# Moving the one-hot transposes from the tensor engine and PSUM bank 4 to DMA transposes issued by the sync engine

A Trainium2 kernel in raw Bass, reviewed for correctness before it was run.

## The reference

~~~python
import numpy as np
import jax
import jax.numpy as jnp
def _softmax(x, axis=-1):
    return jax.nn.softmax(x, axis=axis)
def _gelu(x):
    return jax.nn.gelu(x, approximate=True)
def _silu(x):
    return jax.nn.silu(x)
def _sigmoid(x):
    return jax.nn.sigmoid(x)
def _layernorm(x, axis=-1, eps=1e-5):
    m = jnp.mean(x, axis=axis, keepdims=True)
    v = jnp.var(x, axis=axis, keepdims=True)
    return (x - m) / jnp.sqrt(v + eps)
def _scatter_add(tgt, idx, src, axis=0):
    return tgt.at[idx].add(src)
def _segment_sum(src, seg, n):
    return jax.ops.segment_sum(src, seg, n)
kernel_name = 'mk_conv_preact_d2_conv_nchw256_746050'
def setup_inputs(seed: int = 0):
    np.random.seed(seed)
    _w = jnp.asarray
    def _rec_inputs():
        import jax
        import jax.numpy as jnp
        _gk = jax.random.key(seed)
        x = -0.000125 + 0.9999 * jax.random.normal(jax.random.fold_in(_gk, 1), (8, 256, 128, 128), jnp.float32)
        return x
    x = _rec_inputs()
    def _L0_conv_setup():
        import jax, jax.numpy as jnp
        import numpy as np
        FC, FH, FW, CS = (8, 2, 2, 8)
        key = jax.random.key(seed)
        ks = jax.random.split(key, 6)
        n, c, h, w = (8, 256, 128, 128)
        hd = 256
        return {'x': jax.random.normal(ks[0], (n, c, h, w), dtype=jnp.float32), 'Wp': jax.random.normal(ks[1], (2 * hd, c), dtype=jnp.float32) * 0.05, 'bp': jax.random.normal(ks[2], (2 * hd,), dtype=jnp.float32) * 0.05, 'Wm': jax.random.normal(ks[3], (c, hd), dtype=jnp.float32) * 0.05, 'bm': jax.random.normal(ks[4], (c,), dtype=jnp.float32) * 0.05, 'alpha': jnp.ones((1,), jnp.float32), 'beta': jnp.zeros((1,), jnp.float32)}
    _L0_conv_all = _L0_conv_setup()
    _L0_conv_in = {k: v for k, v in _L0_conv_all.items() if k in ('Wp', 'bp', 'Wm', 'bm', 'alpha', 'beta', )}
    del _L0_conv_all
    def _L1_conv_setup():
        import jax, jax.numpy as jnp
        import numpy as np
        import math
        DCT_H = 64
        DCT_W = 64
        CHANNEL = 256
        REDUCTION = 16
        def _dct_basis(L, POS):
            f = np.arange(L)[:, None].astype(np.float64)
            p = np.arange(POS)[None, :].astype(np.float64)
            b = np.cos(np.pi * f * (p + 0.5) / POS) / math.sqrt(POS)
            b[1:] *= math.sqrt(2.0)
            return b
        def _dct_filters(h, w):
            L = h
            bh = _dct_basis(L, h)
            bw = _dct_basis(L, w)
            filt = np.einsum('lh,lw->lhw', bh, bw)
            return jnp.asarray(filt, dtype=jnp.float32)
        key = jax.random.key(seed)
        k1, k2, k3 = jax.random.split(key, 3)
        N, C, H, W = (32, CHANNEL, DCT_H, DCT_W)
        Cr = C // REDUCTION
        x = jax.random.normal(k1, (N, C, H, W), dtype=jnp.float32)
        w1 = jax.random.normal(k2, (Cr, C), dtype=jnp.float32) * (1.0 / math.sqrt(C))
        w2 = jax.random.normal(k3, (C, Cr), dtype=jnp.float32) * (1.0 / math.sqrt(Cr))
        return {'x': x, 'w1': w1, 'w2': w2}
    _L1_conv_all = _L1_conv_setup()
    _L1_conv_in = {k: v for k, v in _L1_conv_all.items() if k in ('w1', 'w2', )}
    del _L1_conv_all
    return {
        "x": x,
        "L0_conv_Wp": _L0_conv_in["Wp"],
        "L0_conv_bp": _L0_conv_in["bp"],
        "L0_conv_Wm": _L0_conv_in["Wm"],
        "L0_conv_bm": _L0_conv_in["bm"],
        "L0_conv_alpha": _L0_conv_in["alpha"],
        "L0_conv_beta": _L0_conv_in["beta"],
        "L1_conv_w1": _L1_conv_in["w1"],
        "L1_conv_w2": _L1_conv_in["w2"],
    }
def reference(x, L0_conv_Wp, L0_conv_bp, L0_conv_Wm, L0_conv_bm, L0_conv_alpha, L0_conv_beta, L1_conv_w1, L1_conv_w2):
    import jax
    import jax.numpy as jnp
    def _L0_conv_ref(x, Wp, bp, Wm, bm, alpha, beta):
        import jax, jax.numpy as jnp
        import numpy as np
        FC, FH, FW, CS = (8, 2, 2, 8)
        fc, fh, fw, cs = (FC, FH, FW, CS)
        n, c, h, w = x.shape
        sh, sw = (h // fh, w // fw)
        m, l, s = (n * fc * fh * fw, sh * sw, cs * cs)
        y = jnp.einsum('nchw,dc->ndhw', x, Wp) + bp[None, :, None, None]
        sc = y.shape[1] // fc
        y = y.reshape(n, fc, sc, fh, sh, fw, sw).transpose(0, 1, 3, 5, 2, 4, 6)
        y = y.reshape(m, sc, sh, sw)
        center = y.reshape(m, sc, cs, sh // cs, cs, sw // cs).mean(axis=(3, 5))
        xf = y.reshape(m, sc, l).transpose(0, 2, 1)
        cf = center.reshape(m, sc, s).transpose(0, 2, 1)
        scv = sc // 2
        x_point, x_value = (xf[..., :scv], xf[..., scv:])
        c_point, c_value = (cf[..., :scv], cf[..., scv:])
        nx = x_point / jnp.maximum(jnp.linalg.norm(x_point, axis=2, keepdims=True), 1e-12)
        nc = c_point / jnp.maximum(jnp.linalg.norm(c_point, axis=2, keepdims=True), 1e-12)
        sim = jnp.einsum('mlc,msc->mls', nx, nc)
        sim = jax.nn.sigmoid(alpha * sim + beta)
        max_v = sim.max(axis=2)
        max_i = sim.argmax(axis=2)
        idx = (max_i + s * jnp.arange(m)[:, None]).reshape(-1)
        mv = max_v.reshape(-1)
        xv = x_value.reshape(m * l, scv)
        cv = c_value.reshape(m * s, scv)
        cat_x = jnp.concatenate([xv, jnp.ones((m * l, 1), y.dtype)], axis=1)
        cat_c = jnp.concatenate([cv, jnp.ones((m * s, 1), y.dtype)], axis=1)
        agg = cat_c.at[idx].add(mv[:, None] * cat_x)
        agg = agg[:, :-1] / agg[:, -1:]
        disp = mv[:, None] * agg[idx]
        disp = disp.reshape(n, fc, fh, fw, sh, sw, scv).transpose(0, 1, 6, 2, 4, 3, 5)
        disp = disp.reshape(n, fc * scv, h, w)
        out = jnp.einsum('nchw,dc->ndhw', disp, Wm) + bm[None, :, None, None]
        return out
    def _L1_conv_ref(x, w1, w2):
        import jax, jax.numpy as jnp
        import numpy as np
        import math
        DCT_H = 64
        DCT_W = 64
        CHANNEL = 256
        REDUCTION = 16
        def _dct_basis(L, POS):
            f = np.arange(L)[:, None].astype(np.float64)
            p = np.arange(POS)[None, :].astype(np.float64)
            b = np.cos(np.pi * f * (p + 0.5) / POS) / math.sqrt(POS)
            b[1:] *= math.sqrt(2.0)
            return b
        def _dct_filters(h, w):
            L = h
            bh = _dct_basis(L, h)
            bw = _dct_basis(L, w)
            filt = np.einsum('lh,lw->lhw', bh, bw)
            return jnp.asarray(filt, dtype=jnp.float32)
        N, C, H, W = x.shape
        filt = _dct_filters(H, W)
        freq = jnp.einsum('nchw,lhw->ncl', x, filt)
        y = jnp.mean(freq, axis=2)
        h = jax.nn.relu(y @ w1.T)
        s = jax.nn.sigmoid(h @ w2.T)
        return x * s[:, :, None, None]
    def _gn(v, G=32, eps=1e-5):
        B_, C_, H_, W_ = v.shape
        g = v.reshape(B_, G, C_ // G, H_, W_)
        m = jnp.mean(g, axis=(2, 3, 4), keepdims=True)
        s = jnp.var(g, axis=(2, 3, 4), keepdims=True)
        return ((g - m) / jnp.sqrt(s + eps)).reshape(v.shape)
    def _ln_c(v, eps=1e-6):
        m = jnp.mean(v, axis=1, keepdims=True)
        s = jnp.var(v, axis=1, keepdims=True)
        return (v - m) / jnp.sqrt(s + eps)
    def _ln_t(v, eps=1e-5):
        m = jnp.mean(v, axis=-1, keepdims=True)
        s = jnp.var(v, axis=-1, keepdims=True)
        return (v - m) / jnp.sqrt(s + eps)
    def _to_tokens(v):
        B_, C_, H_, W_ = v.shape
        return v.reshape(B_, C_, H_ * W_).transpose(0, 2, 1)
    def _from_tokens(t, like):
        B_, C_, H_, W_ = like.shape
        return t.transpose(0, 2, 1).reshape(B_, C_, H_, W_)
    x = x + _L0_conv_ref(_gn(x), L0_conv_Wp, L0_conv_bp, L0_conv_Wm, L0_conv_bm, L0_conv_alpha, L0_conv_beta)
    x = x + _L1_conv_ref(_gn(x), L1_conv_w1, L1_conv_w2)
    return x
_drawn_inputs = setup_inputs
def setup_inputs(seed=0):
    import zlib
    import numpy as np
    out = dict(_drawn_inputs(seed))
    spreads = {}
    factors = {'L1_conv_w1': 4.734, 'L1_conv_w2': 4.346}
    for name, (base, spread) in spreads.items():
        noise = np.random.default_rng([zlib.crc32(name.encode()), seed]).standard_normal(out[name].shape)
        drawn = base * np.exp(spread * noise) if base else spread * noise
        out[name] = jnp.asarray(drawn.astype(out[name].dtype))
    for name, factor in factors.items():
        out[name] = (out[name] * factor).astype(out[name].dtype)
    return out
~~~

## The kernel before

This version passed the check below.

Parts that the change does not touch are left out, as marked.

~~~python
from contextlib import ExitStack
import concourse.bass as bass
from concourse import mybir
F32 = mybir.dt.float32
F32R = mybir.dt.float32r
BF16 = mybir.dt.bfloat16
ALU = mybir.AluOpType
ACT = mybir.ActivationFunctionType
AX = mybir.AxisListType
P = 128
HEADS = 8
CH = 32
CENTRES = 64
CS = 8
EPS = 1e-5
NORM2_MIN = 1e-24
LN_SCALE = 2.0 ** 20
LN2 = 0.6931471805599453
GATHER = 21
MIX = 22
ADD = 23
AHEAD = 4
SLOTS = 32
CENTRE_LEAD = 8
HOTS = 18
CHUNKS = 4
SIGS = 24
def upto(index, each=1):
    return max(0, each * (index + 1))
def cluster_block(nc, x, wp_t, bp_col, bv_diag, wm_t, bm_col, alpha, beta, w1_t, w2_t, first_centre, out):
    N, C, H, W = x.shape
    K = C // P
    RH, RW = H // 2, W // 2
    ROWS = 4
    PX = ROWS * RW
    TILES = PX // P
    GROUPS = RH // ROWS
    PER = 4 * GROUPS
    NG = N * PER
    KT = HEADS // 2
    HS = HEADS * CENTRES
    M = HEADS * CH // P
    HPM = HEADS // M
    AGG = 2 * (CH + 1)
    HIDDEN = w1_t.shape[1]
    BANDS = H // ROWS
    UNITS = K * BANDS
    BLOCKS = H // CS
    STEPS = NG + ADD + 8
# ... lines 50 to 52 left out
    tmp = nc.dram_tensor("mixed", (NG, P, K * PX), F32, kind="Internal").ap()
# ... lines 54 to 74 left out
    with ctx:
        def sb(name, shape, dt=F32):
            return ctx.enter_context(nc.sbuf_tensor(name, shape, dt))
        def sem(name):
            return ctx.enter_context(nc.semaphore(name))
# ... lines 80 to 112 left out
        aggf = sb("aggf", [P, KT, CH])
        den = sb("den", [P, KT, 1])
        chunk = sb("chunk", [P, CHUNKS, ROWS * W])
        pool4 = sb("pool4", [P, K, BANDS, BLOCKS])
# ... lines 117 to 122 left out
        cn2 = pl[:, :, :].rearrange("p k s -> p (k s)")
        cvd = sb("cvd", [P, 2, 4, KT, CH])
        bvd0 = sb("bvd0", [P, KT, CH])
        bvd = sb("bvd", [P, 2, KT, CH])
        bpf = sb("bpf", [P, 2, M])
        st1 = sb("st1", [P, M, 2 * GROUPS, 6])
# ... lines 129 to 133 left out
        ident = sb("ident", [P, P])
        identb = sb("identb", [P, P], BF16)
        gsum = sb("gsum", [P, P])
        hsum = sb("hsum", [P, HPM, CH])
# ... lines 138 to 150 left out
        var2, rstd2, log2, tm2 = (small[:, c:c + 2] for c in (24, 26, 28, 30))
        trace, gate_in, gate_sum = small[:, 32:34], small[:, 34:36], small[:, 38:40]
        hidden = small[0:HIDDEN, 36:37]
        gate_by_rstd, tmp2 = small[:, 42:44], small[:, 48:50]
        mean1, square1, pair = small[:, 50:52], small[:, 52:54], small[:, 56:60].rearrange("p (m e) -> p m e", e=2)
        scale = [small[:, 60 + 4 * b:62 + 4 * b] for b in range(2)]
        offset = [small[:, 62 + 4 * b:64 + 4 * b] for b in range(2)]
        bank = [ctx.enter_context(nc.psum_tensor(f"bank{i}", [P, 512], F32)) for i in range(8)]
        y_ps = bank[0][:, :].rearrange("p (m f) -> p m f", m=M)
        n_ps = bank[0]
        s_ps = [bank[1], bank[2]]
        v_ps = bank[3][:, :].rearrange("p (t h c) -> p t h c", t=TILES, h=HEADS)
        t_ps = bank[4][:, :].bitcast(BF16).rearrange("p (k f) -> p k f", k=KT)
        a_ps = bank[5][:, 0:KT * AGG].rearrange("p (k c) -> p k c", k=KT)
        g_ps = bank[6]
        d_ps = bank[6][:, :].rearrange("p (m f) -> p m f", m=M)
        o_ps = bank[7][:, :].rearrange("p (m f) -> p m f", m=M)
        f_ps = bank[4]
        s_const = sem("const_loaded")
        s_zero = sem("cleared")
        s_ident = sem("identity_ready")
        s_wm = sem("mix_weights_high")
        s_wml = sem("mix_weights_low")
        s_x = sems("x_loaded", 8)
        s_chunk = sems("chunk_loaded", CHUNKS)
# ... lines 176 to 182 left out
        s_sq = sem("y_squared")
        s_sim = sems("similar", TILES)
        s_rk = sem("ranked")
        s_hot = sems("one_hot", TILES)
        s_v = sem("values")
        s_vs = sem("values_scaled")
        s_n2 = sem("norms")
        s_nc = sem("norms_guarded")
        s_rn = sem("norms_inverted")
        s_z = sem("argument")
        s_ez = sem("exponential")
        s_mv = sem("similarity")
        s_t = sem("transposed")
        s_te = sem("transposed_kept")
        s_v1 = sem("values_part1")
        s_r1 = sem("values_rest1")
        s_v2 = sem("values_part2")
        s_v3 = sem("values_part3")
        s_agg = sem("aggregated")
        s_tread = sem("aggregate_read")
        s_tab = sem("table_ready")
        s_g = sem("gathered")
        s_d = sem("weighted")
        s_dt = sem("weighted_transposed")
        s_dh = sem("weighted_high")
# ... lines 208 to 221 left out
        s_f = sem("chain_projected")
        s_fr = sem("chain_read")
        s_var = sem("variance")
        s_rstd = sem("rstd_estimated")
# ... lines 226 to 242 left out
        fold_links, gate_links = (2, 6, 7, 8, 9), (2, 4, 5)
        order, step_of = {}, {}
        for at in range(len(fold_links)):
            order["fold", 0, at], step_of["fold", 0, at] = len(order) + 1, -1
        for i in range(STEPS):
            for n, link in fold_at(i):
                if link in fold_links:
                    at = fold_links.index(link)
                    order["fold", n, at], step_of["fold", n, at] = len(order) + 1, i
            for n, link in gate_at(i):
                if link in gate_links:
                    at = gate_links.index(link)
                    order["gate", n, at], step_of["gate", n, at] = len(order) + 1, i
        def used_until(i):
            return max(order[use] for use in order if step_of[use] <= i)
        @block.sync
        def _(sp):
            for dst, src in ((bp_s, bp_col), (bm_s, bm_col), (alpha_s, alpha), (beta_s, beta), (s0_s, first_centre),
                             (bvd0[:, :, :], bv_diag), (w1s[:, :, :], w1_t.rearrange("(k p) r -> p k r", p=P)),
                             (w2s[:, :], w2_t), (ws[:, :, 0:C], wm_t.rearrange("(k p) d -> p k d", p=P)),
                             (wraw[:, :, :], wp_t.rearrange("(k p) d -> p k d", p=P))):
                sp.dma_start(dst, src).then_inc(s_const, 16)
            def load_chunk(u):
                n, c = u // UNITS, u % UNITS
                k, b = c % K, c // K
                sp.wait_ge(s_squared, upto(u - CHUNKS))
                sp.dma_start(chunk[:, u % CHUNKS], xb[n, :, k, b * ROWS * W:(b + 1) * ROWS * W]
                             ).then_inc(s_chunk[u % CHUNKS], 16)
            def load_x(G):
                n, fh, fw, g = place(G)
                row, col = fh * RH + g * ROWS, fw * RW
                sp.wait_ge(s_x[G % 8], upto(G // 8 - 1, 16 * K))
                if G >= SLOTS:
                    sp.wait_ge(s_tmp[(G - SLOTS) % 4], upto((G - SLOTS) // 4, 16))
                    sp.wait_ge(s_bn, upto(G - SLOTS))
                for k in range(K):
                    sp.dma_start(xr[:, G % SLOTS, k].rearrange("p (a b) -> p a b", b=RW),
                                 xf[n, :, k, row:row + ROWS, col:col + RW]).then_inc(s_x[G % 8], 16)
            def store_mixed(J):
                sp.wait_ge(s_res, upto(J))
                sp.wait_ge(s_tmp[J % 4], upto(J // 4 - 1, 16))
                sp.dma_start(tmp[J], xr[:, J % SLOTS].rearrange("p k f -> p (k f)")).then_inc(s_tmp[J % 4], 16)
            def band_groups(n, b):
                fh, g = b // GROUPS, b % GROUPS
                first = n * PER + fh * 2 * GROUPS + g
                return first, first + GROUPS
            def load_band(q, n, b, before):
                sp.wait_ge(s_out[q % 2], upto(before // 2, 16 * 2 * K))
                for f, G in enumerate(band_groups(n, b)):
                    sp.wait_ge(s_tmp[G % 4], upto(G // 4, 16))
                    sp.dma_start(fin[:, q % 2, f].rearrange("p k f -> p (k f)"), tmp[G]).then_inc(s_fin[q % 2], 16)
            def store_band(q, n, b, halves):
                for f in range(2):
                    for k in range(K):
                        sp.dma_start(of[n, :, k, b * ROWS:(b + 1) * ROWS, f * RW:(f + 1) * RW],
                                     halves[f][:, k].rearrange("p (r c) -> p r c", c=RW)).then_inc(s_out[q % 2], 16)
            for u in range(CHUNKS):
                load_chunk(u)
            for G in range(AHEAD):
                load_x(G)
            for u in range(CHUNKS, min(N * UNITS, UNITS + CHUNKS)):
                load_chunk(u)
            for i in range(STEPS):
                if AHEAD <= i + AHEAD < NG:
                    load_x(i + AHEAD)
                if on(i - ADD) and i - ADD < NG - 2 * GROUPS:
                    store_mixed(i - ADD)
                for n, b in scale_at(i + 2):
                    load_band(n * BANDS + b, n, b, n * BANDS + b - 2)
                for n, c in units_at(i - 2):
                    if n * UNITS + c + CHUNKS < N * UNITS:
                        load_chunk(n * UNITS + c + CHUNKS)
                for n, b in scale_at(i - 1):
                    u = n * BANDS + b
                    sp.wait_ge(s_scaled, upto(u))
                    store_band(u, n, b, [fin[:, u % 2, f] for f in range(2)])
            n, half = N - 1, BANDS // 2
            for j in range(2):
                load_band(n * BANDS + half + j, n, j, n * BANDS - 2 + j)
            for j in range(BANDS):
                q = n * BANDS + j
                for s in s_last:
                    sp.wait_ge(s, upto(j))
                if j < half:
                    store_band(q, n, half + j, [xr[:, j], xr[:, j + GROUPS]])
# ... lines 328 to 331 left out
            for e in range(2):
                sp.wait_ge(s_out[e], upto(N * half - 1, 16 * 2 * K))
        @block.gpsimd
        def _(pool):
            pool.memset(ident[:, :], 0.0)
            pool.memset(identb[:, :], 0.0)
            pool.memset(gsum[:, :], 1.0 / 8)
            pool.memset(hsum[:, :, :], 1.0)
            pool.drain()
            pool.affine_select(out=ident[:, :], in_=ident[:, :], compare_op=ALU.not_equal, fill=1.0, base=0,
                               pattern=[[-1, P]], channel_multiplier=1)
            pool.affine_select(out=identb[:, :], in_=identb[:, :], compare_op=ALU.not_equal, fill=1.0, base=0,
                               pattern=[[-1, P]], channel_multiplier=1)
            gs = gsum[:, :].rearrange("p (j e) -> p j e", e=8)
# ... lines 346 to 355 left out
            def read(kind, n, link):
                pool.wait_ge(s_fr, upto(order[kind, n, link] - 1))
            def weights_low(n, half):
                d = slice(half * C, half * C + C)
# ... lines 360 to 429 left out
            def table_mean(R):
# ... lines 431 to 437 left out
                pool.tensor_tensor(aggf[:, :, :], aggf[:, :, :], bvd[:, n % 2], ALU.add)
                pool.wait_ge(s_g, upto((R - 1) * GROUPS - 1))
                table_part(R, 0)
                pool.drain()
# ... lines 442 to 501 left out
            for i in range(STEPS):
                G0, G2, G3, J1 = i, i - 2, i - 3, i - GATHER
                if on(G3):
                    pool.wait_ge(s_v2, upto(G3))
                    pool.tensor_tensor(vpart[:, 2], vals[:, G3 % 2], vpart[:, 1], ALU.subtract).then_inc(s_v3, 1)
                for n, link in fold_at(i):
                    if link == 0:
# ... lines 509 to 532 left out
                R = (i - 19) // GROUPS
                if (i - 19) % GROUPS == 0 and 0 <= R < 4 * N:
                    table_mean(R)
                R = (i - 20) // GROUPS
                if (i - 20) % GROUPS == 0 and 0 <= R < 4 * N:
                    table_rest(R)
                R = (i - 1 + CENTRE_LEAD) // GROUPS
# ... lines 540 to 559 left out
                if on(J1):
                    pool.wait_ge(s_dh, upto(J1))
                    pool.wait_ge(s_o, upto(J1 - 1))
                    pool.tensor_tensor(dl[:, :, :], dsq[:, :, :], dh[:, :, :].bitcast(F32),
                                       ALU.subtract).then_inc(s_dl, 1)
        @block.scalar
        def _(act):
# ... lines 567 to 569 left out
            nc.scalar.activation(lnn[:, 0:1], s0_s, ACT.Ln, scale=0.0, bias=lnbias)
            nc.scalar.activation(wmh[:, :, :], ws[:, :, 0:C], ACT.Copy).then_inc(s_wm, 1)
            def square_chunk(n, c):
                k, b, u = c % K, c // K, n * UNITS + c
# ... lines 574 to 581 left out
            def weights_high(n, half):
                d = slice(half * C, half * C + C)
                act.wait_ge(s_ws, upto(n))
                nc.scalar.activation(wph[:, :, d], ws[:, :, d], ACT.Copy).then_inc(s_wph, 1)
            def projected(kind, n, link):
                act.wait_ge(s_f, upto(order[kind, n, link] - 1))
            def channel_sums(n, k):
                act.wait_ge(s_squared, upto(n * UNITS + UNITS - 1))
# ... lines 590 to 604 left out
            def centres(n):
                projected("fold", n, 2)
                for m in range(M):
                    op = nc.scalar.activation(cen[:, m].rearrange("p r s -> p (r s)"), f_ps[:, m * 256:(m + 1) * 256],
                                              ACT.Identity, scale=1.0 / (CS * CS), bias=bpf[:, n % 2, m:m + 1])
                op.then_inc(s_fr, 1)
            def centre_values(n):
                projected("fold", n, 3)
                nc.scalar.activation(cvd[:, n % 2].rearrange("p r k c -> p (r k c)"), f_ps[:, :], ACT.Copy,
                                     scale=keep_mean).then_inc(s_fr, 1)
            def centre_norms(n):
                act.wait_ge(s_fr, upto(order["fold", n, 4] - 1))
                nc.scalar.activation(crs[:, :], cn2, ACT.Ln, scale=LN_SCALE)
                act.drain()
                nc.scalar.activation(crs[:, :], crs[:, :], ACT.Exp, scale=-0.5, bias=lnbias).then_inc(s_cni, 1)
            def centres_high(R):
                b, r = R % 2, R % 4
                act.wait_ge(s_cen, upto(R // 4))
                act.wait_ge(s_sim[TILES - 1], upto((R - 1) * GROUPS - 1))
                for h in range(HPM):
                    p, c = slice(CH * h, CH * h + CH), slice(h * CENTRES, (h + 1) * CENTRES)
# ... lines 626 to 638 left out
            def gate(n):
                projected("gate", n, 2)
                nc.scalar.activation(gate_sum, f_ps[:, 0:2], ACT.Exp, scale=-1.0).then_inc(s_fr, 1)
                act.drain()
                nc.scalar.activation(tmp2, gate_sum, ACT.Identity, bias=ones[:, 0:1]).then_inc(s_gexp, 1)
# ... lines 644 to 656 left out
            for i in range(STEPS):
# ... lines 658 to 664 left out
                for n, c in units_at(i - 1):
                    square_chunk(n, c)
                if on(G3):
                    act.wait_ge(s_r1, upto(G3))
                    nc.scalar.activation(vpart[:, 1], vals[:, G3 % 2], ACT.Copy).then_inc(s_v2, 1)
                for n, link in fold_at(i):
                    if link in (0, 1):
# ... lines 672 to 687 left out
                R = (i - 19) // GROUPS
                if (i - 19) % GROUPS == 0 and 0 <= R < 4 * N:
                    hold_totals(R)
                R = (i + CENTRE_LEAD) // GROUPS
                if (i + CENTRE_LEAD) % GROUPS == 0 and R < 4 * N and R % 4:
                    centres_high(R)
                if on(G1):
                    b = bpf[:, G1 // PER % 2]
                    act.wait_ge(s_yp, upto(G1))
                    act.wait_ge(s_sim[TILES - 1], upto(G1 - 1))
                    for m in range(M):
                        op = nc.scalar.activation(yh[:, m], y_ps[:, m], ACT.Identity, bias=b[:, m:m + 1])
                    op.then_inc(s_yh, 1)
                if i % PER == 0 and PER <= i < NG:
                    weights_high(i // PER, 0)
                if on(G2):
                    act.wait_ge(s_z, upto(G2))
                    nc.scalar.activation(zarg[:, G2 % 2], zarg[:, G2 % 2], ACT.Exp, scale=-1.0, bias=nbeta)
                    act.drain()
                    nc.scalar.activation(ez[:, G2 % 2], zarg[:, G2 % 2], ACT.Identity, bias=ones[:, 0:1]
                                         ).then_inc(s_ez, 1)
                if on(G1):
                    act.wait_ge(s_n2, upto(G1 - 1))
                    for m in range(M):
                        op = nc.scalar.activation(ysq[:, m], y_ps[:, m], ACT.Square, bias=b[:, m:m + 1])
                    op.then_inc(s_sq, 1)
                if on(G3):
                    act.wait_ge(s_t, upto(G3))
                    act.wait_ge(s_g, upto(G3 - HOTS))
                    nc.scalar.activation(hot_t[:, G3 % HOTS], t_ps, ACT.Copy).then_inc(s_te, 1)
                if i % PER == 1 and PER < i < NG:
                    act.wait_ge(s_v, upto(i - 2))
                    weights_high(i // PER, 1)
                if on(G0):
                    act.wait_ge(s_x[G0 % 8], upto(G0 // 8, 16 * K))
                    act.wait_ge(s_v, upto(G0 - 2))
                    act.wait_ge(s_xl, upto(G0 - 2))
                    nc.scalar.activation(xh[:, G0 % 2], xr[:, G0 % SLOTS], ACT.Copy).then_inc(s_xh, 1)
                if on(J1):
                    act.wait_ge(s_dt, upto(J1))
                    act.wait_ge(s_o, upto(J1 - 1))
                    act.wait_ge(s_dl, upto(J1 - 1))
                    nc.scalar.activation(dh[:, :, :], d_ps, ACT.Copy)
                    nc.scalar.activation(dsq[:, :, :], d_ps, ACT.Copy).then_inc(s_dh, 1)
                if on(G2):
                    act.wait_ge(s_vs, upto(G2))
                    act.wait_ge(s_agg, upto(G2 - 1))
                    nc.scalar.activation(vpart[:, 0], vals[:, G2 % 2], ACT.Copy).then_inc(s_v1, 1)
                for n, link in gate_at(i):
                    if link == 2:
# ... lines 738 to 750 left out
        def _(dve):
            V = nc.vector
# ... lines 753 to 759 left out
            V.memset(lnbias, LN2 * 10)
            dve.wait_ge(s_const, 16 * 10)
            V.tensor_scalar(nbeta, beta_s, -1.0, None, ALU.mult)
            V.tensor_scalar(keep_s, alpha_s, 0.0, None, ALU.not_equal)
            dve.drain()
            V.tensor_tensor(keep_s, keep_s, s0_s, ALU.max)
            V.tensor_scalar(half_alpha, alpha_s, -0.5, None, ALU.mult)
            V.tensor_scalar(more_alpha, alpha_s, 1.5, None, ALU.mult)
            dve.drain()
            V.tensor_scalar(keep_mean, keep_s, 1.0 / (CS * CS), None, ALU.mult)
            dve.drain().then_inc(s_zero, 1)
            def pool_chunk(n, c):
                k, b, u = c % K, c // K, n * UNITS + c
                dve.wait_ge(s_chunk[u % CHUNKS], upto(u // CHUNKS, 16))
                V.tensor_reduce(pool4[:, k, b], chunk[:, u % CHUNKS].rearrange("p (r b c) -> p b r c", b=BLOCKS, c=CS),
                                axis=AX.XY, op=ALU.add).then_inc(s_pooled, 1)
            def folded_bias(n):
                V.tensor_tensor(bpf[:, n % 2], bp_s, f_ps[:, 0:2], ALU.subtract)
                vb = f_ps[:, C:2 * C].rearrange("p (k j c) -> p k j c", k=KT, j=2)
                for j in range(2):
                    h = slice(64 * j, 64 * j + 64)
                    op = V.tensor_tensor(bvd[h, n % 2], bvd0[h], vb[h, :, j, :], ALU.subtract)
                op.then_inc(s_fr, 1)
            def centre_squares(n):
                V.tensor_scalar(cn2, f_ps[:, :], NORM2_MIN, None, ALU.max).then_inc(s_fr, 1)
            def region_statistics(n, r):
                for m in range(M):
                    V.bn_aggr(st4[:, r, m], st1[:, m, r % 2 * GROUPS:(r % 2 + 1) * GROUPS].rearrange("p a b -> p (a b)"))
            def projected(kind, n, link):
                dve.wait_ge(s_f, upto(order[kind, n, link] - 1))
            for c in range(UNITS):
                pool_chunk(0, c)
            projected("fold", 0, 0)
            V.tensor_copy(gst1.rearrange("p k e -> p (k e)"), f_ps[:, 0:4]).then_inc(s_fr, 1)
            projected("fold", 0, 1)
            folded_bias(0)
            projected("fold", 0, 4)
            centre_squares(0)
            for i in range(STEPS):
                G1, G2, J1, J3 = i - 1, i - 2, i - GATHER, i - ADD
                if on(G2):
                    dve.wait_ge(s_n2, upto(G2))
                    V.tensor_scalar(rnorm[:, G2 % 2], n_ps[:, 0:TILES * HEADS], NORM2_MIN, None,
                                    ALU.max).then_inc(s_nc, 1)
                if on(J3):
                    dve.wait_ge(s_o, upto(J3))
                    V.tensor_tensor(xr[:, J3 % SLOTS], xr[:, J3 % SLOTS], o_ps, ALU.add).then_inc(s_res, 1)
                if on(G2):
                    sims = [s_ps[t][:, :].rearrange("p (h s) -> p h s", h=HEADS) for t in range(TILES)]
                    for t in range(TILES):
                        dve.wait_ge(s_sim[t], upto(G2))
                        op = V.tensor_reduce(rank[:, t], sims[t], axis=AX.X, op=ALU.max)
                    op.then_inc(s_rk, 1)
                if on(J1):
                    dve.wait_ge(s_g, upto(J1))
                    dve.wait_ge(s_dt, upto(J1 - 1))
                    V.tensor_tensor(gath[:, :].rearrange("p (a c) -> p a c", c=CH),
                                    g_ps[:, :].rearrange("p (a c) -> p a c", c=CH),
                                    mv[:, J1 % SIGS].rearrange("p t (h o) -> p (t h) o", o=1).broadcast_to(
                                        [P, TILES * HEADS, CH]), ALU.mult).then_inc(s_d, 1)
                if on(G2):
                    dve.wait_ge(s_rk, upto(G2))
                    dve.wait_ge(s_rn, upto(G2))
                    V.tensor_tensor(zarg[:, G2 % 2], rank[:, :, :].rearrange("p t h -> p (t h)"), rnorm[:, G2 % 2],
                                    ALU.mult).then_inc(s_z, 1)
                    dve.wait_ge(s_agg, upto(G2 - 2))
                    for t in range(TILES):
                        V.tensor_tensor(hot[:, G2 % 2, t].rearrange("p (h s) -> p h s", h=HEADS), sims[t],
                                        rank[:, t].rearrange("p (h o) -> p h o", o=1).broadcast_to(
                                            [P, HEADS, CENTRES]), ALU.is_equal).then_inc(s_hot[t], 1)
                for n, link in fold_at(i):
                    if link == 2:
                        projected("fold", n, 0)
                        V.tensor_copy(gst1.rearrange("p k e -> p (k e)"), f_ps[:, 0:4]).then_inc(s_fr, 1)
                    if link == 6:
                        projected("fold", n, 1)
                        folded_bias(n)
                    if link == 9:
                        projected("fold", n, 4)
                        centre_squares(n)
                for n, link in gate_at(i):
                    if link == 2:
                        projected("gate", n, 0)
                        V.tensor_copy(gst2.rearrange("p k e -> p (k e)"), f_ps[:, 0:4]).then_inc(s_fr, 1)
                    if link == 4:
                        projected("gate", n, 1)
                        V.tensor_scalar(hidden, f_ps[0:HIDDEN, 0:1], 0.0, None, ALU.max).then_inc(s_fr, 1)
                R = (i - 19) // GROUPS
                if (i - 19) % GROUPS == 0 and 0 <= R < 4 * N:
                    dve.wait_ge(s_tread, upto(R))
                    V.reciprocal(den[:, :, :], den[:, :, :]).then_inc(s_rec, 1)
                if on(G2):
                    dve.wait_ge(s_ez, upto(G2))
                    sig = mv[:, G2 % SIGS]
                    V.reciprocal(sig.rearrange("p t h -> p (t h)"), ez[:, G2 % 2]).then_inc(s_mv, 1)
                    dve.wait_ge(s_v3, upto(G2 - 2))
                    V.reciprocal(vals[:, G2 % 2, :, :, CH:CH + 1].rearrange("p t h o -> p (t h) o"),
                                 ez[:, G2 % 2].rearrange("p (f o) -> p f o", o=1))
                if on(G1):
                    dve.wait_ge(s_sq, upto(G1))
                    for m in range(M):
                        op = V.scalar_tensor_tensor(yl[:, m], y_ps[:, m], bpf[:, G1 // PER % 2, m:m + 1],
                                                    yh[:, m].bitcast(F32), ALU.add, ALU.subtract)
                    op.then_inc(s_yl, 1)
                if on(G2):
                    dve.wait_ge(s_mv, upto(G2))
                    dve.wait_ge(s_v, upto(G2))
                    V.tensor_tensor(vals[:, G2 % 2, :, :, 0:CH].rearrange("p t h c -> p (t h) c"),
                                    v_ps.rearrange("p t h c -> p (t h) c"),
                                    sig.rearrange("p t (h o) -> p (t h) o", o=1).broadcast_to(
                                        [P, TILES * HEADS, CH]), ALU.mult).then_inc(s_vs, 1)
                if on(J3):
                    n, fh, fw, g = place(J3)
                    dve.wait_ge(s_res, upto(J3))
                    if fh == fw:
                        corner = xr[:, J3 % SLOTS, :, g * ROWS:g * ROWS + (RW + 1) * (ROWS - 1) + 1:RW + 1]
# ... lines 876 to 881 left out
                if on(J3) and J3 % GROUPS == GROUPS - 1:
                    dve.wait_ge(s_bn, upto(J3))
                    region_statistics(J3 // PER, J3 // GROUPS % 4)
                for n, link in gate_at(i):
                    if link == 0:
                        V.tensor_reduce(trace, diag[:, :, :], axis=AX.X, op=ALU.add)
                        dve.drain().then_inc(s_gsum, 1)
                    if link == 5:
                        dve.wait_ge(s_gexp, upto(n))
                        V.reciprocal(tmp2, tmp2).then_inc(s_grec, 1)
            n, b2 = N - 1, (N - 1) % 2
            dve.wait_ge(s_ab, upto(n))
            for j in range(BANDS):
                q = n * BANDS + j
                if j < BANDS // 2:
                    band = xr[:, j:j + GROUPS + 1:GROUPS, 1]
                else:
                    dve.wait_ge(s_fin[q % 2], upto(n * BANDS // 2 + (j - BANDS // 2) // 2, 32))
                    band = fin[:, q % 2, :, 1]
                V.tensor_scalar(band, band, scale[b2][:, 1:2], offset[b2][:, 1:2], ALU.mult,
                                ALU.add).then_inc(s_last[1], 1)
        @block.tensor
        def _(pe):
# ... lines 905 to 912 left out
            def clear(kind, n, link):
                pe.wait_ge(s_fr, upto(order[kind, n, link] - 2))
            def group_sums(sums, seen, n):
                pe.wait_ge(seen, upto(n))
# ... lines 917 to 957 left out
                    op.then_inc(s_f, 1)
                if link == 2:
                    for m in range(M):
                        op = mm(f_ps[:, m:m + 1], w2s[:, m * P:(m + 1) * P], hidden, start=True, stop=True)
                    op.then_inc(s_f, 1)
            for link in range(5):
                clear("fold", 0, link)
                fold(0, link)
            for i in range(STEPS):
                G1, G2, G3, J1, J2 = i - 1, i - 2, i - 3, i - GATHER, i - MIX
                for n, link in fold_at(i):
                    if link in fold_links:
                        pe.wait_ge(s_te, upto(min(G3, NG) - 1))
                        clear("fold", n, fold_links.index(link))
                        fold(n, fold_links.index(link))
                for n, link in gate_at(i):
                    if link in gate_links:
                        pe.wait_ge(s_te, upto(min(G3, NG) - 1))
                        clear("gate", n, gate_links.index(link))
                        gate(n, gate_links.index(link))
                if on(G2):
                    pe.wait_ge(s_sq, upto(G2))
                    pe.wait_ge(s_yl, upto(G2))
                    for t in range(TILES):
                        for m in range(M):
                            c = HEADS * t + HPM * m
                            op = mm(n_ps[:, c:c + HPM], ysq[:, m, t * P:(t + 1) * P], hsum[:, :, 0], start=True,
                                    stop=True)
                    op.then_inc(s_n2, 1)
                    R = G2 // GROUPS
                    if G2 % GROUPS == 0:
                        pe.wait_ge(s_c, upto(R))
                    for t in range(TILES):
                        px = slice(t * P, (t + 1) * P)
                        pe.wait_ge(s_hot[t], upto(G2 - 1))
                        for m in range(M):
                            op = three(s_ps[t][:, m * 256:(m + 1) * 256],
                                       [((yh[:, m, px], yl[:, m, px]), (ch[:, R % 2, m], cl[:, R % 2, m]))])
                        op.then_inc(s_sim[t], 1)
                if on(J1):
                    pe.wait_ge(s_te, upto(J1))
                    pe.wait_ge(s_dh, upto(J1 - 1))
                    if J1 % GROUPS == 0:
                        pe.wait_ge(s_tab, upto(J1 // GROUPS))
                    for t in range(TILES):
                        for kt in range(KT):
                            c = t * 256 + kt * 64
                            for part in range(3):
                                op = mm(g_ps[:, c:c + 64], hot_t[:, J1 % HOTS, kt, t * P:(t + 1) * P],
                                        tab[:, J1 // GROUPS % 2, part, kt].rearrange("p j c -> p (j c)"),
                                        start=part == 0, stop=part == 2)
                    op.then_inc(s_g, 1)
                if on(G1):
                    b = G1 % 2
# ... lines 1012 to 1019 left out
                    op.then_inc(s_yp, 1)
                if on(G2):
                    b = G2 % 2
                    pe.wait_ge(s_vs, upto(G2 - 1))
                    if G2 % PER == 0:
                        pe.wait_ge(s_wpl, upto(2 * (G2 // PER) + 1))
                    for t in range(TILES):
                        px = slice(t * P, (t + 1) * P)
                        op = three(v_ps[:, t].rearrange("p h c -> p (h c)"),
                                   [((xh[:, b, k, px], xl[:, b, k, px]),
                                     (wph[:, k, C:2 * C], wpl[:, k, C:2 * C])) for k in range(K)])
                    op.then_inc(s_v, 1)
                if on(G3):
                    pe.wait_ge(s_te, upto(G3 - 1))
                    pe.wait_ge(s_fr, used_until(i))
                    for t in range(TILES):
                        pe.wait_ge(s_hot[t], upto(G3))
                        for kt in range(KT):
                            op = nc.tensor.transpose(t_ps[:, kt, t * P:(t + 1) * P],
                                                     hot[:, G3 % 2, t, kt * P:(kt + 1) * P], identb[:, :])
                    op.then_inc(s_t, 1)
                if on(J1):
                    pe.wait_ge(s_d, upto(J1))
                    for m in range(M):
                        for t in range(TILES):
                            c = t * 256 + m * P
                            op = nc.tensor.transpose(d_ps[:, m, t * P:(t + 1) * P], gath[:, c:c + P], ident[:, :])
                    op.then_inc(s_dt, 1)
                if on(J2):
                    pe.wait_ge(s_dl, upto(J2))
                    pe.wait_ge(s_res, upto(J2 - 1))
                    if J2 == 0:
                        pe.wait_ge(s_wml, 1)
# ... lines 1053 to 1056 left out
                    op.then_inc(s_o, 1)
                if on(G3):
                    if G3 % GROUPS == 0:
                        pe.wait_ge(s_tread, upto(G3 // GROUPS - 1))
                        mm(a_ps, zero[:, 0:P], zero[:, :].rearrange("p (k c) -> p k c", k=KT), start=True, stop=False,
                           skip_group_check=True)
                    pe.wait_ge(s_v3, upto(G3))
                    for t in range(TILES):
                        for kt in range(KT):
                            for part in range(3):
                                op = mm(a_ps[:, kt, :], hot[:, G3 % 2, t, kt * P:(kt + 1) * P],
                                        vpart[:, part, t, 2 * kt:2 * kt + 2, :].rearrange("p h c -> p (h c)"),
                                        start=False, stop=False, skip_group_check=True)
                    if G3 % GROUPS == GROUPS - 1:
                        op = mm(a_ps, zero[:, 0:P], zero[:, :].rearrange("p (k c) -> p k c", k=KT), start=False,
                                stop=True, skip_group_check=True)
                    op.then_inc(s_agg, 1)
def kernel(**inputs):
# ... lines 1075 to 1079 left out
    C = a["x"].shape[1]
# ... lines 1081 to 1100 left out
    for name in arrays:
        arrays[name] = _np.ascontiguousarray(arrays[name])
        args.append(nc.dram_tensor(name, arrays[name].shape, _mybir.dt.from_np(arrays[name].dtype),
                                   kind="ExternalInput").ap())
    args.append(nc.dram_tensor("out", a["x"].shape, _mybir.dt.from_np(a["x"].dtype), kind="ExternalOutput").ap())
# ... lines 1106 to 1108 left out
~~~

## The change

The one-hot matrix of each pixel group has to be transposed so that the gather matmul can use it as its stationary operand. The change takes this off the tensor engine and off the scalar engine's PSUM evacuation. The sync queue now issues one bf16 DMA transpose per 128-pixel tile, straight from `hot` into the `hot_t` ring. Bank 4 is then left to the fold and gate chains alone, so their waits against the transposes go away, and `s_te` now counts DMA completions.

~~~diff
--- before.py
+++ after.py
@@ -159,9 +159,8 @@
         y_ps = bank[0][:, :].rearrange("p (m f) -> p m f", m=M)
         n_ps = bank[0]
         s_ps = [bank[1], bank[2]]
         v_ps = bank[3][:, :].rearrange("p (t h c) -> p t h c", t=TILES, h=HEADS)
-        t_ps = bank[4][:, :].bitcast(BF16).rearrange("p (k f) -> p k f", k=KT)
         a_ps = bank[5][:, 0:KT * AGG].rearrange("p (k c) -> p k c", k=KT)
         g_ps = bank[6]
         d_ps = bank[6][:, :].rearrange("p (m f) -> p m f", m=M)
         o_ps = bank[7][:, :].rearrange("p (m f) -> p m f", m=M)
@@ -191,9 +190,8 @@
         s_rn = sem("norms_inverted")
         s_z = sem("argument")
         s_ez = sem("exponential")
         s_mv = sem("similarity")
-        s_t = sem("transposed")
         s_te = sem("transposed_kept")
         s_v1 = sem("values_part1")
         s_r1 = sem("values_rest1")
         s_v2 = sem("values_part2")
@@ -252,10 +250,8 @@
             for n, link in gate_at(i):
                 if link in gate_links:
                     at = gate_links.index(link)
                     order["gate", n, at], step_of["gate", n, at] = len(order) + 1, i
-        def used_until(i):
-            return max(order[use] for use in order if step_of[use] <= i)
         @block.sync
         def _(sp):
             for dst, src in ((bp_s, bp_col), (bm_s, bm_col), (alpha_s, alpha), (beta_s, beta), (s0_s, first_centre),
                              (bvd0[:, :, :], bv_diag), (w1s[:, :, :], w1_t.rearrange("(k p) r -> p k r", p=P)),
@@ -281,8 +277,13 @@
             def store_mixed(J):
                 sp.wait_ge(s_res, upto(J))
                 sp.wait_ge(s_tmp[J % 4], upto(J // 4 - 1, 16))
                 sp.dma_start(tmp[J], xr[:, J % SLOTS].rearrange("p k f -> p (k f)")).then_inc(s_tmp[J % 4], 16)
+            def transpose_hot(G):
+                sp.wait_ge(s_g, upto(G - HOTS))
+                for t in range(TILES):
+                    sp.wait_ge(s_hot[t], upto(G))
+                    sp.dma_start_transpose(hot_t[:, G % HOTS, :, t * P:(t + 1) * P], hot[:, G % 2, t]).then_inc(s_te, 16)
             def band_groups(n, b):
                 fh, g = b // GROUPS, b % GROUPS
                 first = n * PER + fh * 2 * GROUPS + g
                 return first, first + GROUPS
@@ -302,8 +303,10 @@
                 load_x(G)
             for u in range(CHUNKS, min(N * UNITS, UNITS + CHUNKS)):
                 load_chunk(u)
             for i in range(STEPS):
+                if on(i - 3):
+                    transpose_hot(i - 3)
                 if AHEAD <= i + AHEAD < NG:
                     load_x(i + AHEAD)
                 if on(i - ADD) and i - ADD < NG - 2 * GROUPS:
                     store_mixed(i - ADD)
@@ -710,12 +713,8 @@
                     act.wait_ge(s_n2, upto(G1 - 1))
                     for m in range(M):
                         op = nc.scalar.activation(ysq[:, m], y_ps[:, m], ACT.Square, bias=b[:, m:m + 1])
                     op.then_inc(s_sq, 1)
-                if on(G3):
-                    act.wait_ge(s_t, upto(G3))
-                    act.wait_ge(s_g, upto(G3 - HOTS))
-                    nc.scalar.activation(hot_t[:, G3 % HOTS], t_ps, ACT.Copy).then_inc(s_te, 1)
                 if i % PER == 1 and PER < i < NG:
                     act.wait_ge(s_v, upto(i - 2))
                     weights_high(i // PER, 1)
                 if on(G0):
@@ -822,8 +821,9 @@
                     dve.wait_ge(s_rn, upto(G2))
                     V.tensor_tensor(zarg[:, G2 % 2], rank[:, :, :].rearrange("p t h -> p (t h)"), rnorm[:, G2 % 2],
                                     ALU.mult).then_inc(s_z, 1)
                     dve.wait_ge(s_agg, upto(G2 - 2))
+                    dve.wait_ge(s_te, upto(G2 - 2, 16 * TILES))
                     for t in range(TILES):
                         V.tensor_tensor(hot[:, G2 % 2, t].rearrange("p (h s) -> p h s", h=HEADS), sims[t],
                                         rank[:, t].rearrange("p (h o) -> p h o", o=1).broadcast_to(
                                             [P, HEADS, CENTRES]), ALU.is_equal).then_inc(s_hot[t], 1)
@@ -966,14 +966,12 @@
             for i in range(STEPS):
                 G1, G2, G3, J1, J2 = i - 1, i - 2, i - 3, i - GATHER, i - MIX
                 for n, link in fold_at(i):
                     if link in fold_links:
-                        pe.wait_ge(s_te, upto(min(G3, NG) - 1))
                         clear("fold", n, fold_links.index(link))
                         fold(n, fold_links.index(link))
                 for n, link in gate_at(i):
                     if link in gate_links:
-                        pe.wait_ge(s_te, upto(min(G3, NG) - 1))
                         clear("gate", n, gate_links.index(link))
                         gate(n, gate_links.index(link))
                 if on(G2):
                     pe.wait_ge(s_sq, upto(G2))
@@ -994,9 +992,9 @@
                             op = three(s_ps[t][:, m * 256:(m + 1) * 256],
                                        [((yh[:, m, px], yl[:, m, px]), (ch[:, R % 2, m], cl[:, R % 2, m]))])
                         op.then_inc(s_sim[t], 1)
                 if on(J1):
-                    pe.wait_ge(s_te, upto(J1))
+                    pe.wait_ge(s_te, upto(J1, 16 * TILES))
                     pe.wait_ge(s_dh, upto(J1 - 1))
                     if J1 % GROUPS == 0:
                         pe.wait_ge(s_tab, upto(J1 // GROUPS))
                     for t in range(TILES):
@@ -1028,17 +1026,8 @@
                         op = three(v_ps[:, t].rearrange("p h c -> p (h c)"),
                                    [((xh[:, b, k, px], xl[:, b, k, px]),
                                      (wph[:, k, C:2 * C], wpl[:, k, C:2 * C])) for k in range(K)])
                     op.then_inc(s_v, 1)
-                if on(G3):
-                    pe.wait_ge(s_te, upto(G3 - 1))
-                    pe.wait_ge(s_fr, used_until(i))
-                    for t in range(TILES):
-                        pe.wait_ge(s_hot[t], upto(G3))
-                        for kt in range(KT):
-                            op = nc.tensor.transpose(t_ps[:, kt, t * P:(t + 1) * P],
-                                                     hot[:, G3 % 2, t, kt * P:(kt + 1) * P], identb[:, :])
-                    op.then_inc(s_t, 1)
                 if on(J1):
                     pe.wait_ge(s_d, upto(J1))
                     for m in range(M):
                         for t in range(TILES):
~~~

## The check

The check is the build for the chip, then a run in the instruction-level simulator with its race detector on. The run must end, and the outputs must be finite and agree with the reference within bounds. The ways it can end:

A. it passes
B. a data race: two accesses to the same memory (SBUF, PSUM or DRAM) that nothing orders, a PSUM bank conflict among them
C. a semaphore race: a wait that different increments can meet, or an increment or clear that is not ordered with a wait and can change what the wait sees
D. deadlock or hang: instructions wait on each other for ever, whether the build finds the cycle, the simulator stops, or the run times out
E. NaN or inf turns up in an output or on the way
F. wrong values: finite, but they differ from the reference by more than the check allows
G. a read of memory that was never written or still holds another tile's data, or an access out of bounds
H. the build refuses the kernel: no space, an operand or instruction that the hardware rules do not allow, or a check of the builder such as low-precision accumulation
I. the chip stops the program with an error

## The review, before the run

The sizes are TILES=2, KT=4, GROUPS=16, NG=512, HOTS=18 and STEPS=543. Each group adds 2 × 16 = 32 to `s_te`.

**Bank 4.** `t_ps` is gone and only `f_ps` remains. `clear` waits `s_fr` for every earlier read, so dropping the `s_te` and `used_until` waits is safe.

**`hot` read by the aggregation matmuls.** The removed block held `pe.wait_ge(s_hot[t], upto(G3))`. The similarity block still waits `upto(G2 - 1)`, which is the same value, in every step where G2 is on. At i=514 only G3 is on. There `s_v3` follows `s_vs`, which the vector engine signals after its one-hot writes. Safe.

**`hot_t` ring.** `sp.wait_ge(s_g, upto(G - HOTS))` protects slot reuse. At step i it asks for group i-21, which PE gathers early in its own step i. Safe.

**Lost transitive order on ACT.** Without `s_t`, the `xh`, `wph`, `vpart` and `dh` writes still have their own waits on `s_v`, `s_yp`, `s_agg`, `s_r1` and `s_o`. No gap in the lines shown.

**Deadlock.** SP step i needs DVE step i-1 (`s_hot`), PE step i (`s_g`) and the early `s_res` of DVE step i. DVE step i needs `s_te` only from SP step i-1. No cycle. The last transpose is issued at i=514, inside STEPS.

**Layout and dtype.** `hot[:, G % 2, t]` is [128, 512] in two-byte elements, and the destination is [128, 4, 128] at a 256-byte offset. The natural result is out[p, k, q] = in[q, 128k+p], as before. All transposes come from SP, so there is one transposing stream. The three-dimensional destination relies on the builder accepting that form, which leaves a small build risk.

**`s_te`, the least trusted place.** Every transpose of every group increments this one semaphore. `transpose_hot` waits for `s_g` and `s_hot`, but never for the previous transposes. The vector engine then waits on an intermediate count: `dve.wait_ge(s_te, upto(G2 - 2, 16 * TILES))`.

Take G2=2. The wait is for 32 and is meant to show that group 0 has been read. `hot` for group 1 was written one step earlier, under a wait for 0. SP may therefore have issued group 1's two transposes already. Four DMAs, worth up to 64, can be in flight on `s_te` when the vector engine waits for 32.

That 32 can come from a mixture, such as 16 from group 0 and 16 from group 1. The vector engine would then overwrite `hot[:, 0]` while a group 0 transpose is still reading it. The same holds for every later group: when DVE waits for 32·(G2-1), groups G2-2 and G2-1 can both be outstanding.

Issue order on SP does not help. The Trainium skill's DMA page says completion is not FIFO per issuing engine. It also says two DMAs in flight on one semaphore can satisfy a wait meant for the first, and advises one semaphore per in-flight slot.

The older code follows that rule. `load_x` uses eight semaphores and waits `s_x[G % 8]` for its previous use before issuing. `store_mixed` does the same with `s_tmp[J % 4]`. `transpose_hot` has neither the split nor the wait. Two semaphores by group parity would be enough, because group G is issued only after DVE has waited for group G-2.

The PE wait `upto(J1, 16 * TILES)` lags 18 groups behind. PE's `s_hot` wait in the same step already implies DVE's wait for a later group, so it is sound only if the DVE wait is.

**Numerics.** The one-hot values are exact in bf16. No new NaN source.

Chances: A 9%, B 7%, C 66%, D 2%, E 1%, F 4%, G 1%, H 9%, I 1%.

Forecast: C

## The result

The version failed with a semaphore race.

~~~text
SemaphoreRace: DVE (I-34130) waits for semaphore $138 transposed_kept >= 32, which can be met by SP (I-221) (incremented it to 16), SP (I-223) (incremented it to 32) and also by SP (I-229) (incremented it to 48), SP (I-231) (incremented it to 64): on hardware the wait may pass after either.
~~~

## The repair

A later version passed the same check. Against the failing version:

~~~diff
--- before.py
+++ after.py
@@ -185,19 +185,19 @@
         s_hot = sems("one_hot", TILES)
         s_v = sem("values")
         s_vs = sem("values_scaled")
         s_n2 = sem("norms")
         s_nc = sem("norms_guarded")
         s_rn = sem("norms_inverted")
         s_z = sem("argument")
         s_ez = sem("exponential")
         s_mv = sem("similarity")
-        s_te = sem("transposed_kept")
+        s_te = sems("transposed", 4)
         s_v1 = sem("values_part1")
         s_r1 = sem("values_rest1")
         s_v2 = sem("values_part2")
         s_v3 = sem("values_part3")
         s_agg = sem("aggregated")
         s_tread = sem("aggregate_read")
         s_tab = sem("table_ready")
         s_g = sem("gathered")
         s_d = sem("weighted")
@@ -274,21 +274,23 @@
                 for k in range(K):
                     sp.dma_start(xr[:, G % SLOTS, k].rearrange("p (a b) -> p a b", b=RW),
                                  xf[n, :, k, row:row + ROWS, col:col + RW]).then_inc(s_x[G % 8], 16)
             def store_mixed(J):
                 sp.wait_ge(s_res, upto(J))
                 sp.wait_ge(s_tmp[J % 4], upto(J // 4 - 1, 16))
                 sp.dma_start(tmp[J], xr[:, J % SLOTS].rearrange("p k f -> p (k f)")).then_inc(s_tmp[J % 4], 16)
             def transpose_hot(G):
                 sp.wait_ge(s_g, upto(G - HOTS))
+                sp.wait_ge(s_te[G % 4], upto(G // 4 - 1, 16 * TILES))
                 for t in range(TILES):
                     sp.wait_ge(s_hot[t], upto(G))
-                    sp.dma_start_transpose(hot_t[:, G % HOTS, :, t * P:(t + 1) * P], hot[:, G % 2, t]).then_inc(s_te, 16)
+                    sp.dma_start_transpose(hot_t[:, G % HOTS, :, t * P:(t + 1) * P], hot[:, G % 2, t]
+                                           ).then_inc(s_te[G % 4], 16)
             def band_groups(n, b):
                 fh, g = b // GROUPS, b % GROUPS
                 first = n * PER + fh * 2 * GROUPS + g
                 return first, first + GROUPS
             def load_band(q, n, b, before):
                 sp.wait_ge(s_out[q % 2], upto(before // 2, 16 * 2 * K))
                 for f, G in enumerate(band_groups(n, b)):
                     sp.wait_ge(s_tmp[G % 4], upto(G // 4, 16))
                     sp.dma_start(fin[:, q % 2, f].rearrange("p k f -> p (k f)"), tmp[G]).then_inc(s_fin[q % 2], 16)
@@ -816,19 +818,20 @@
                                     g_ps[:, :].rearrange("p (a c) -> p a c", c=CH),
                                     mv[:, J1 % SIGS].rearrange("p t (h o) -> p (t h) o", o=1).broadcast_to(
                                         [P, TILES * HEADS, CH]), ALU.mult).then_inc(s_d, 1)
                 if on(G2):
                     dve.wait_ge(s_rk, upto(G2))
                     dve.wait_ge(s_rn, upto(G2))
                     V.tensor_tensor(zarg[:, G2 % 2], rank[:, :, :].rearrange("p t h -> p (t h)"), rnorm[:, G2 % 2],
                                     ALU.mult).then_inc(s_z, 1)
                     dve.wait_ge(s_agg, upto(G2 - 2))
-                    dve.wait_ge(s_te, upto(G2 - 2, 16 * TILES))
+                    if G2 >= 2:
+                        dve.wait_ge(s_te[(G2 - 2) % 4], upto((G2 - 2) // 4, 16 * TILES))
                     for t in range(TILES):
                         V.tensor_tensor(hot[:, G2 % 2, t].rearrange("p (h s) -> p h s", h=HEADS), sims[t],
                                         rank[:, t].rearrange("p (h o) -> p h o", o=1).broadcast_to(
                                             [P, HEADS, CENTRES]), ALU.is_equal).then_inc(s_hot[t], 1)
                 for n, link in fold_at(i):
                     if link == 2:
                         projected("fold", n, 0)
                         V.tensor_copy(gst1.rearrange("p k e -> p (k e)"), f_ps[:, 0:4]).then_inc(s_fr, 1)
                     if link == 6:
@@ -987,19 +990,19 @@
                         pe.wait_ge(s_c, upto(R))
                     for t in range(TILES):
                         px = slice(t * P, (t + 1) * P)
                         pe.wait_ge(s_hot[t], upto(G2 - 1))
                         for m in range(M):
                             op = three(s_ps[t][:, m * 256:(m + 1) * 256],
                                        [((yh[:, m, px], yl[:, m, px]), (ch[:, R % 2, m], cl[:, R % 2, m]))])
                         op.then_inc(s_sim[t], 1)
                 if on(J1):
-                    pe.wait_ge(s_te, upto(J1, 16 * TILES))
+                    pe.wait_ge(s_te[J1 % 4], upto(J1 // 4, 16 * TILES))
                     pe.wait_ge(s_dh, upto(J1 - 1))
                     if J1 % GROUPS == 0:
                         pe.wait_ge(s_tab, upto(J1 // GROUPS))
                     for t in range(TILES):
                         for kt in range(KT):
                             c = t * 256 + kt * 64
                             for part in range(3):
                                 op = mm(g_ps[:, c:c + 64], hot_t[:, J1 % HOTS, kt, t * P:(t + 1) * P],
                                         tab[:, J1 // GROUPS % 2, part, kt].rearrange("p j c -> p (j c)"),
~~~

## Why

**The fault.** `transpose_hot` sends every transpose of every group to one semaphore with `.then_inc(s_te, 16)`. On the sync queue it waits for `s_g` and `s_hot` and has no wait on `s_te`, so the previous group's transposes may still be in flight. The vector engine then waits on a count part-way up that semaphore: `dve.wait_ge(s_te, upto(G2 - 2, 16 * TILES))`. With TILES=2 a group adds 32.

**Which trip.** On the vector engine the awaited value is 32·(G2-1), so 32 belongs to G2=2, step i=4. That wait is meant to show that group 0's transposes have finished reading `hot[:, 0]`, which is written next.

**How four increments compete:**

- SP step 3 issues group 0's two transposes, which bring the semaphore to 16 and 32.
- DVE step 3 handles G2=1. Its `s_te` wait is for `upto(-1)`, which is 0. It writes `hot[:, 1]` and raises `s_hot[t]` to 2.
- SP step 4 calls `transpose_hot(1)`. It needs `s_hot[t]` at 2 and `s_g` at 0. Both can hold before DVE reaches its wait, so two more transposes are issued, worth 48 and 64.
- DVE step 4 waits for 32 while four DMAs worth 64 may be in flight.

These are the four increments in the message. Completions of different DMAs are not ordered by their issue, so 32 can be made up partly of group 1's increments. Group 2 cannot join in, because its `s_hot` comes only after this wait.

Before the change, `s_te` was raised by 1 per group by one ACT instruction, on one in-order engine. A running count was then sound. The move to DMA kept the single counter and only scaled it.

**What the repair does.** `s_te = sems("transposed", 4)` and `.then_inc(s_te[G % 4], 16)` remove the fault. Group 1 now counts on `s_te[1]`, so only group 0's two transposes can bring `s_te[0]` to 32. The two tiles of one group still share a semaphore, which is harmless because the wait asks for their full sum.

The DVE and PE waits change to match: `s_te[(G2 - 2) % 4]` and `s_te[J1 % 4]`. This is a cure, since the ambiguous sum no longer exists.

The added `sp.wait_ge(s_te[G % 4], upto(G // 4 - 1, 16 * TILES))` makes reuse of a semaphore explicit. Group 4 is already held behind group 0 through DVE's wait at G2=2 and the later `s_hot`. Whether the check would pass without this line is not run.

`if G2 >= 2` only skips waits whose target would be 0. The new semaphore name does nothing for the fault.

**A second wait of the same kind.** At J1=510 (i=531) PE waits for 32·511 = 16352, while groups 510 and 511 can bring the count to 16384. No DVE wait covers group 510, because G2=512 is off. The new indexing cures this too. The message names only the DVE wait, so whether the detector would have reported this one is not shown.

**Not settled.** The failing run does not show whether `hot` was in fact overwritten too early. The repaired version keeps the same DMA transposes and passes, so their operand form, layout and numerics were acceptable. A split into two semaphores by parity is not run.

## On a chip

It can do harm: the vector engine could overwrite a half of `hot` that a transpose is still reading, and `hot_t` would then gather wrong table rows with no error. This rests on the Trainium skill's page "DMA: Bandwidth & Descriptors", which reports stale data on trn2 when two DMAs in flight shared one semaphore. How often the timing of this kernel would allow it is not shown.

## The review in hindsight

The review named the fault, the line and the letter. The deciding step was to put numbers on one trip: "Four DMAs, worth up to 64, can be in flight on `s_te` when the vector engine waits for 32." The message lists exactly those four increments. Comparing with `load_x` and `store_mixed`, which split their semaphores and wait for the previous use, pointed to the form the repair took.

There is one real flaw. The review wrote "PE's `s_hot` wait in the same step already implies DVE's wait for a later group" and tied the PE wait's soundness to the DVE wait alone. That `s_hot` wait sits under `if on(G2)`, which is off after i=513, while J1 runs to i=532. For J1=510 no DVE wait covers the group, so the PE wait of 16352 out of 16384 was ambiguous in its own right. Working through the last trips of the loop would have shown it. The suggested split by parity would have covered this case as well, but it is not run.

## What to carry to other kernels

When a step moves from an in-order engine to DMA, look again at every wait on its semaphore: scaling the count by 16 does not by itself keep its meaning. For each wait, add up all increments that may have been issued by then; if the sum can exceed the awaited value, and the later transfers were not issued behind a wait for the earlier ones, the wait does not prove that a particular transfer has finished. Give each transfer in flight, or each group waited for as a whole, its own semaphore, and reuse it only after its full count has been awaited by something that the next issue is ordered after. Check the last trips too, where waits that gave cover earlier have stopped.
